# Two blocks of cross-attention, each followed by top-two routed expert layers

A Trainium2 kernel in raw Bass, and a series of changes to it. Each change is traced through the code, then its result is given.

The kernel runs two blocks over 2048 rows held in `x_res`, each with a projection, an attention, a routing and an expert phase. Sync and gpsimd issue the DMAs; the tensor engine multiplies into PSUM; the scalar and vector engines evacuate, normalise, exponentiate and combine. Queries and keys are cut into parts, kept in DRAM and restacked into `q_stack` and `k_stack`; routed rows are scattered into `slot_in`, processed per 128-row slot tile with the weights of that tile's expert, and gathered back from `slot_out`. Most buffers come in pairs indexed by `u`, and every order between engines is an explicit semaphore count, mostly one set per block in `B[l]`. The asserts give `NC` = 4 chunks and `T` = 16 tiles.

## The inputs

The reference program's inputs, by name, type and shape:

~~~text
x: float32 [8, 256, 256]
ctx_1024: float32 [8, 256, 256]
L0_xattn_in_proj_w: float32 [768, 256]
L0_xattn_in_proj_b: float32 [768]
L0_xattn_out_w: float32 [256, 256]
L0_xattn_out_b: float32 [256]
L0_ffn_router_w: float32 [16, 256]
L0_ffn_gate_up_w: float32 [16, 256, 512]
L0_ffn_down_w: float32 [16, 256, 256]
L0_ffn_shared_gate_w: float32 [512, 256]
L0_ffn_shared_up_w: float32 [512, 256]
L0_ffn_shared_down_w: float32 [256, 512]
L1_xattn_Wq: float32 [256, 256]
L1_xattn_bq: float32 [256]
L1_xattn_Wk: float32 [256, 256]
L1_xattn_bk: float32 [256]
L1_xattn_Wv: float32 [256, 256]
L1_xattn_bv: float32 [256]
L1_xattn_Wo: float32 [256, 256]
L1_xattn_bo: float32 [256]
L1_ffn_W_router: float32 [256, 8]
L1_ffn_b_router: float32 [8]
L1_ffn_W1: float32 [8, 256, 1024]
L1_ffn_b1: float32 [8, 1024]
L1_ffn_W2: float32 [8, 1024, 256]
L1_ffn_b2: float32 [8, 256]
~~~

## The kernel

This version passes the check below. Parts that the changes do not touch are left out, as marked.

~~~python
from contextlib import ExitStack
import concourse.bass as bass
from concourse import mybir
def xattn_moe_program(nc, a, out):
    F32, BF16, F16 = mybir.dt.float32, mybir.dt.bfloat16, mybir.dt.float16
    U32, I32 = mybir.dt.uint32, mybir.dt.int32
    ALU, ACT, AX = mybir.AluOpType, mybir.ActivationFunctionType, mybir.AxisListType
    ds = bass.ds
    P = 128
    N, D = a["x"].shape
    T = N // P
    KD = D // P
    TC = 4
    CW = TC * P
    NC = T // TC
    H, HD = 16, 16
    HB = P // HD
    PARTS = 3
    QK = [(0, 0), (0, 1), (1, 0), (1, 1), (0, 2), (2, 0)]
    KR = len(QK) * HD
    SCALE = float(HD) ** -0.5
    EPS = 1e-5
    V1 = HD + 1
    KV = [1, 2]
    NE = [16, 8]
    NS = [48, 39]
    GROUPS = 2
    SH = 512
    SHB = SH // P
    UPW = [512, 1024]
    HK = [2, 8]
    WCOL = [KD * UPW[l] + HK[l] * D for l in range(2)]
    PIECES = 16
    PER = [PIECES // e for e in NE]
    PCOL = [WCOL[l] // PER[l] for l in range(2)]
    AHEAD = 5
    WS = 64.0
    HS = [64.0, 1.0]
    PASSES = [(0, 0), (1, 0), (0, 1)]
    assert all(s * P >= 2 * N + (e - 1) * (P - 1) for s, e in zip(NS, NE))
    STEPS = lambda n: [1 << i for i in range((n - 1).bit_length())]
    ctx = ExitStack()
    with ctx:
        def sb(name, shape, dt=F32):
            return ctx.enter_context(nc.sbuf_tensor(name, shape, dt))
        def sem(name):
            return ctx.enter_context(nc.semaphore(name))
        def dram(name, shape, dt):
            return nc.dram_tensor(name, shape, dt, kind="Internal").ap()
# ... lines 50 to 62 left out
        QRING = 2 * CW
# ... lines 64 to 67 left out
        FREE = [keep_at[l] // PCOL[l] for l in range(2)]
# ... lines 69 to 130 left out
        bank = ctx.enter_context(nc.psum_tensor("bank", [P, 8, 512], F32))
# ... lines 132 to 144 left out
        def block_sems(l):
            names = """w_in var_ready sd_ready xn_ready bo_added k_mm v_mm tr_mm q_mm kf_ready xT_ready qf_ready
# ... lines 147 to 151 left out
                w_hi w_lo xt_mm rows_hi rowsT_ready up_mm hid_a hidT_ready dn_mm y_ready x_ffn""".split()
            s = {n: sem(f"{n}_{l}") for n in names}
            s["ctx_in"] = [sem(f"ctx_in{u}_{l}") for u in range(2)]
            s["v_in"] = [sem(f"v_in{u}_{l}") for u in range(2)]
            if l == 0:
                s["hid_v"] = sem("hid_v_0")
            s["w_staged"] = [sem(f"w_staged{u}_{l}") for u in range(AHEAD + 1 if l else 2)]
            for n in ("rows_in", "y_stored") + (("b1_in", "b2_in") if l else ()):
                s[n] = [sem(f"{n}{u}_{l}") for u in range(2)]
            s["gathered"] = [sem(f"gathered{g}_{l}") for g in range(GROUPS)]
            return s
        B = [block_sems(l) for l in range(2)]
        sh = {n: sem(f"sh_{n}") for n in ("w_in", "xT_kept", "gu_mm", "act", "hid", "d_mm", "x")}
        class Steps:
            def __init__(self, eng, s, start=0):
                self.eng, self.sem, self.start, self.n = eng, s, start, 0
            def then(self, ins):
                self.n += 1
                ins.then_inc(self.sem, 1)
                self.eng.wait_ge(self.sem, self.start + self.n)
        def after(eng, s, count):
            if not (isinstance(count, int) and count <= 0):
                eng.wait_ge(s, count)
        def in_pairs(eng, n, step):
            step(0, 0)
            step(1, 1)
            with eng.Fori(1, n // 2) as j:
                for u in range(2):
                    step(j * 2 + u, u)
        def in_all_pairs(eng, n, step):
            step(0, 0)
            step(1, 1)
            with eng.Fori(1, n // 2 - 1) as j:
                for u in range(2):
                    step(j * 2 + u, u)
            for i in range(n // 2 * 2 - 2, n):
                step(i, i % 2)
        def least(x, top):
            return min(x, top) if isinstance(x, int) else x
        block = ctx.enter_context(nc.Block())
        @block.sync
        def _(sp):
            def load_attention_weights(l):
# ... lines 195 to 203 left out
                sp.dma_start(router_w[:, :, 0:NE[l]],
                             a[f"router_w{l}"].rearrange("(k p) e -> p k e", p=P)).then_inc(s["w_in"], 16)
                sp.dma_start(router_b[:, 0:NE[l]], a[f"router_b{l}"].to_broadcast([P, NE[l]])).then_inc(s["w_in"], 16)
            def store_parts(parts_d, c, parts, s_stored):
                sp.dma_start(parts_d[ds(c, 1)].rearrange("o p s m t -> p (o s m t)"),
                             parts.rearrange("p s m t -> p (s m t)")).then_inc(s_stored, 16)
            def stack(dst, parts_d, c, which, column, s_in):
                src = parts_d[ds(c, 1)].rearrange("o (h r) s m t -> r (o s m) h t", r=HD)
                for b, pair in enumerate(QK):
                    for m in range(KD):
                        sp.dma_start(dst[HD * b:HD * (b + 1), HB * m:HB * (m + 1), ds(column, CW)],
                                     src[:, pair[which] * KD + m]).then_inc(s_in, 16)
            def project(l):
                s = B[l]
                def step(c, u):
                    after(sp, s["v_mm"], c - 1)
                    sp.dma_start(ctxT[u], a["ctxT"].rearrange("(k p) t -> p k t", p=P)[:, :, ds(c * CW, CW)]).then_inc(s["ctx_in"][u], 16)
                    sp.wait_ge(s["kparts_ready"], c + 1)
                    store_parts(k_parts_d[l], c, k_parts, s["k_stored"])
                    sp.wait_ge(s["k_stored"], c * 16 + 16)
                    stack(k_stack, k_parts_d[l], c, 1, c * CW, s["k_in"])
                    sp.wait_ge(s["qparts_ready"], c + 1)
                    store_parts(q_parts_d[l], c, q_parts, s["q_stored"])
                    sp.wait_ge(s["q_stored"], c * 16 + 16)
                in_pairs(sp, NC, step)
            def attend(l):
                s = B[l]
                KW = KV[l]
                def load_queries(c):
                    if not (isinstance(c, int) and c < 2):
                        sp.wait_ge(s["sc_mm"], (c - 1) * TC * 2 * KW)
                    after(sp, s["q_in"], c * len(QK) * KD * 16)
                    stack(q_stack, q_parts_d[l], c, 0, (c % 2) * CW, s["q_in"])
                def load_values(i, u):
                    after(sp, s["pv_mm"], 2 * (i - 1))
                    first = i if KW == 1 else (i // 2) * 2
                    sp.dma_start(v_tile[u][:, 0:KW].rearrange("p k h c -> p (k h c)"),
                                 v_all[:, ds(first, KW)].rearrange("p k h c -> p (k h c)")).then_inc(s["v_in"][u], 16)
                def place_shift(i):
                    sp.wait_ge(s["nm_ready"], i + 1)
                    sp.dma_start(q_stack[KR:KR + 1, :, ds((i % (2 * TC)) * P, P)], neg_maxT[:]).then_inc(s["shift_in"], 16)
                load_queries(0)
                sp.wait_ge(s["v_ready"], NC)
# ... lines 247 to 260 left out
            def route(l):
# ... lines 262 to 265 left out
                def step(c, u):
                    sp.wait_ge(s["xn_ready"], NC + c + 1)
                    sp.dma_start(xn_all[l][:, ds(c * TC, TC)].rearrange("p t d -> p (t d)"),
                                 xn[u].rearrange("p t d -> p (t d)")).then_inc(s["xn_kept"], 16)
                    sp.wait_ge(s["xn_kept"], c * 16 + 16)
                    if l == 0:
                        sp.wait_ge(s["xT_ready"], NC + c + 1)
                        sp.dma_start(xnT_all[:, :, ds(c * CW, CW)], xnT[u]).then_inc(sh["xT_kept"], 16)
                        sp.wait_ge(sh["xT_kept"], c * 16 + 16)
                in_pairs(sp, NC, step)
# ... lines 276 to 285 left out
                def step(e, u):
                    after(sp, s["w_lo"], e - 1)
                    first = KD * UPW[0]
                    sp.dma_start(staged0[u][:, 0:first].rearrange("p (k n) -> p k n", k=KD),
                                 up[ds(e, 1)].rearrange("o (k p) n -> p (o k) n", p=P)).then_inc(s["w_staged"][u], 16)
                    sp.dma_start(staged0[u][:, first:WCOL[0]].rearrange("p (k n) -> p k n", k=HK[0]),
                                 dn[ds(e, 1)].rearrange("o (k p) n -> p (o k) n", p=P)).then_inc(s["w_staged"][u], 16)
                in_pairs(sp, PIECES, step)
            def load_weights1(lo, hi):
                s = B[1]
                for q in range(lo, hi):
# ... lines 297 to 299 left out
                    if q > AHEAD or stager[q] >= 0:
                        sp.wait_ge(s["w_lo"], max(stager[q], q - AHEAD - 1) + 1)
                    w, k = (a["exp_up1"], KD) if q % 2 == 0 else (a["exp_dn1"], HK[1])
                    sp.dma_start(staged1[q].rearrange("p (k n) -> p k n", k=k),
                                 w[q // 2].rearrange("(k p) n -> p k n", p=P)).then_inc(s["w_staged"][q % (AHEAD + 1)], 16)
            def experts(l):
                s, S = B[l], NS[l]
                sp.wait_ge(s["routed"], 3)
                sp.wait_ge(s["w_lo"], PIECES)
                def step(i, u):
                    if l == 1:
                        e = sp.value_load(expert[0:1, ds(i, 1)], min_val=0, max_val=NE[l] - 1)
                        after(sp, s["hid_a"], (i - 1) * 2)
                        sp.dma_start(b1_col[u], a["exp_b1"][ds(e, 1)].rearrange("o p k -> p (o k)")).then_inc(s["b1_in"][u], 16)
                    if not (isinstance(i, int) and i < 2):
                        store_rows(i - 2, u)
                    if l == 1:
                        sp.dma_start(b2_row[u], a["exp_b2"][ds(e, 1)].to_broadcast([P, D])).then_inc(s["b2_in"][u], 16)
                def store_rows(i, u):
                    sp.wait_ge(s["y_ready"], i + 1)
                    sp.dma_start(slot_out[l][ds(i * P, P), :], y_rows[u]).then_inc(s["y_stored"][u], 16)
                in_all_pairs(sp, S, step)
                for i in range(S - 2, S):
                    store_rows(i, i % 2)
            sp.dma_start(x_res[:], a["x"].rearrange("(t p) d -> p t d", p=P)).then_inc(once["inputs_in"], 16)
            sp.dma_start(consts[:], a["consts"]).then_inc(once["inputs_in"], 16)
            for l in range(2):
                load_attention_weights(l)
                if l == 0:
                    sp.wait_ge(once["zeros_set"], 1)
                    sp.dma_start(slot_in.rearrange("(p r) d -> p (r d)", p=P).rearrange("p (r w) -> p r w", w=512),
                                 zeros.rearrange("p (o w) -> p o w", o=1).to_broadcast([P, NS[0] * D // 512, 512])).then_inc(once["slots_zeroed"], 16)
                else:
                    sp.wait_ge(B[0]["x_ffn"], T)
                project(l)
                attend(l)
# ... lines 336 to 341 left out
                experts(l)
            sp.wait_ge(B[1]["x_ffn"], T)
            sp.dma_start(out.rearrange("(t p) d -> p t d", p=P), x_res[:]).then_inc(once["out_stored"], 16)
            sp.wait_ge(once["out_stored"], 16)
        @block.tensor
        def _(pe):
            mm, tr = nc.tensor.matmul, nc.tensor.transpose
            def project(l):
                s = B[l]
                pe.wait_ge(s["w_in"], 6 * 16)
                if l:
                    pe.wait_ge(B[0]["y_ready"], NS[0])
                def step(c, u):
                    pe.wait_ge(s["ctx_in"][u], (c // 2 + 1) * 16)
# ... lines 356 to 379 left out
            def attend(l):
                s = B[l]
                KW = KV[l]
                NM = 4 * KW
                HM = H // NM
                NP = 2 * KW
                keys = lambda i: i * P if KW == 1 else (i // 2) * (2 * P)
                def maxima(i, lo, hi):
                    if lo == 0:
                        pe.wait_ge(s["q_in"], (i // TC + 1) * len(QK) * KD * 16)
                    for m in range(lo, hi):
                        after(pe, s["max_read"], i * NM + m - 1)
                        for hh in range(HM):
                            h = m * HM + hh
                            last = mm(mx[m % 2][:, hh * KW * P:(hh + 1) * KW * P], q_stack[0:KR, h, ds((i % (2 * TC)) * P, P)],
                                      k_stack[0:KR, h, ds(keys(i), KW * P)], start=True, stop=True)
                        last.then_inc(s["max_mm"], 1)
                def turn_maxima(i, u):
                    pe.wait_ge(s["max_read"], (i + 1) * NM)
                    after(pe, s["norm_done"], i - 1)
                    after(pe, s["nm_ready"], i)
                    tr(misc[0:H, 0:P], neg_max[u][:], ident).then_inc(s["nmt_mm"], 1)
                def scores(i, p):
# ... lines 403 to 406 left out
                    for hh in range(8):
                        h = half * 8 + hh
                        last = mm(sc[p % 2][:, hh // 4, (hh % 4) * P:(hh % 4 + 1) * P], k_stack[0:KR + 1, h, ds(keys(i) + kv * P, P)],
                                  q_stack[0:KR + 1, h, ds((i % (2 * TC)) * P, P)], start=True, stop=True)
                    last.then_inc(s["sc_mm"], 1)
                def values(i, u, half):
                    if half == 0:
# ... lines 414 to 442 left out
                def step(i, u):
                    first, final = isinstance(i, int) and i == 0, isinstance(i, int) and i == T - 1
                    for p in range(NP):
                        scores(i, p)
                        if not final:
                            maxima(i + 1, 2 * p, 2 * p + 2)
                        if p == 0 and not first:
                            turn_back(i - 1)
                    values(i, u, 0)
                    if not final:
                        turn_maxima(i + 1, 1 - u)
                    if not first:
                        turn_attention(i - 1)
                    values(i, u, 1)
                    if not first:
                        project_out(i - 1)
                pe.wait_ge(s["k_in"], NC * len(QK) * KD * 16)
                pe.wait_ge(s["ones_set"], 2)
                pe.wait_ge(s["xT_ready"], NC)
                pe.wait_ge(s["kf_ready"], NC)
# ... lines 463 to 473 left out
                def step(c, u):
                    pe.wait_ge(s["xn_ready"], NC + c + 1)
                    pe.wait_ge(s["xT_ready"], NC + c)
                    for t in range(TC):
                        for k in range(KD):
                            last = tr(trT[:, k, t * P:(t + 1) * P], xn[u][:, t, k * P:(k + 1) * P], ident)
                    last.then_inc(s["tr_mm"], 1)
                    pe.wait_ge(s["xT_ready"], NC + c + 1)
                    after(pe, s["lg_ready"], c - 1)
                    for t in range(TC):
                        for k in range(KD):
                            last = mm(rP[u][:, t * E:(t + 1) * E], xnT[u][:, k, t * P:(t + 1) * P], router_w[:, k, 0:E],
                                      start=k == 0, stop=k == KD - 1)
                    last.then_inc(s["r_mm"], 1)
# ... lines 488 to 499 left out
                def step(c, u):
                    for m in range(SHB):
                        after(pe, sh["hid"], c * SHB + m - 1)
                        for k in range(KD):
                            last = mm(sgP[m % 2], sh_gate[:, k, m * P:(m + 1) * P], xnT_all[:, k, ds(c * CW, CW)], start=k == 0, stop=k == KD - 1)
                        last.then_inc(sh["gu_mm"], 1)
                        for k in range(KD):
                            last = mm(suP[m % 2], sh_up[:, k, m * P:(m + 1) * P], xnT_all[:, k, ds(c * CW, CW)], start=k == 0, stop=k == KD - 1)
                        last.then_inc(sh["gu_mm"], 1)
                    pe.wait_ge(sh["hid"], (c + 1) * SHB)
                    after(pe, sh["x"], c)
                    for t in range(TC):
                        for k in range(SHB):
                            last = mm(sdP[:, t // 2, (t % 2) * D:(t % 2 + 1) * D], sh_hid[u][:, k, t * P:(t + 1) * P], sh_down[:, k],
                                      start=k == 0, stop=k == SHB - 1)
                    last.then_inc(sh["d_mm"], 1)
                in_pairs(pe, NC, step)
            def experts(l):
                s, S = B[l], NS[l]
                UB, KW = UPW[l] // P, HK[l]
                if l == 0:
                    pe.wait_ge(sh["hid"], NC * SHB)
                    pe.wait_ge(sh["x"], NC)
                else:
                    pe.wait_ge(s["xT_ready"], 2 * NC)
                    pe.wait_ge(s["lg_ready"], NC)
                pe.wait_ge(s["routed"], 3)
                pe.wait_ge(s["w_lo"], PIECES)
                def experts_of(i, n):
                    return nc.values_load_multi_w_load_instructions(expert[0:1, ds(i, n)], engines=[mybir.EngineType.PE],
                                                                    min_val=0, max_val=NE[l] - 1)[1]
                def weights(e, second, part, lo, n):
                    piece, lo = (e, lo + second * KD * UPW[0]) if l == 0 else (e * 2 + second, lo)
                    return wts[l][:, ds(piece * 2 + part, 1), lo:lo + n].rearrange("p o c -> p (o c)")
                def may_turn(i, u):
                    pe.wait_ge(s["rows_in"][u], (i // 2 + 1) * 16)
                    after(pe, s["rowsT_ready"], i - 1)
                def turn_rows(i, u):
                    for k in range(KD):
                        last = tr(rowsTP[u][:, k * P:(k + 1) * P], rows[u][:, k * P:(k + 1) * P], ident)
                    last.then_inc(s["xt_mm"], 1)
                def may_multiply(i):
                    pe.wait_ge(s["rowsT_ready"], i + 1)
                    if l == 0:
                        after(pe, s["hid_v"], i - 1)
                    else:
                        after(pe, s["hid_a"], (i - 1) * 2)
                def first_product(e, u):
                    for m in range(UB):
                        n = 0
                        for w, x in PASSES:
                            for k in range(KD):
                                last = mm(upP[u][:, m // (UB // 2), m % (UB // 2) * P:(m % (UB // 2) + 1) * P],
                                          weights(e, 0, w, k * UPW[l] + m * P, P), rowsT[u][x][:, k],
                                          start=n == 0, stop=n == len(PASSES) * KD - 1)
                                n += 1
                        if m % (UB // 2) == UB // 2 - 1:
                            last.then_inc(s["up_mm"], 1)
                def second_product(i, e, u):
                    after(pe, s["y_ready"], i - 1)
                    n = 0
                    for half in range(2 if l else 1):
                        pe.wait_ge(s["hidT_ready"], i * (4 if l else 2) + 2 * half + 2)
                        for k in range(half * 4, min(half * 4 + 4, KW)):
                            for w, x in PASSES:
                                last = mm(yP[u], hidT[u][x][:, k], weights(e, 1, w, k * D, D),
                                          start=n == 0, stop=n == len(PASSES) * KW - 1)
                                n += 1
                    last.then_inc(s["dn_mm"], 1)
                def step(i, u):
                    left = S - 1 - i if isinstance(i, int) else S
                    if u == 0:
                        loaded[:] = experts_of(i, 3 if left > 1 else left + 1)
                    e = loaded[u]
                    if left > 0:
                        e_next = loaded[u + 1]
                        may_multiply(i + 1)
                        if left > 1:
                            may_turn(i + 2, u)
                            turn_rows(i + 2, u)
                        first_product(e_next, 1 - u)
                    second_product(i, e, u)
                loaded = []
                for i in range(2):
                    may_turn(i, i)
                    turn_rows(i, i)
                may_multiply(0)
                first_product(experts_of(0, 1)[0], 0)
                in_all_pairs(pe, S, step)
            pe.wait_ge(once["inputs_in"], 32)
            for l in range(2):
                project(l)
                attend(l)
                route(l)
                dispatch(l)
                if l == 0:
                    shared()
                experts(l)
        @block.scalar
        def _(act):
            fn = nc.scalar.activation
            def project(l):
                s = B[l]
                def step(c, u):
                    act.wait_ge(s["var_ready"], c + 1)
                    fn(std[:], var_eps[:], ACT.Sqrt).then_inc(s["sd_ready"], 1)
                    act.wait_ge(s["k_mm"], c + 1)
                    after(act, s["kparts_ready"], c)
                    for m in range(KD):
                        last = fn(kf[:, m], kP[:, m], ACT.Identity, bias=bqk[:, 1, m:m + 1])
                    last.then_inc(s["kf_ready"], 1)
                    act.wait_ge(s["tr_mm"], c + 1)
                    after(act, s["q_mm"], c - 1)
                    fn(xnT[u], trT, ACT.Copy).then_inc(s["xT_ready"], 1)
                    act.wait_ge(s["q_mm"], c + 1)
                    after(act, s["qparts_ready"], c)
                    for m in range(KD):
                        last = fn(qf[:, m], qP[:, m], ACT.Identity, bias=bqk[:, 0, m:m + 1])
                    last.then_inc(s["qf_ready"], 1)
                in_pairs(act, NC, step)
            def attend(l):
                s = B[l]
                KW = KV[l]
                NP = 2 * KW
                def step(i, u):
                    first = isinstance(i, int) and i == 0
                    for p in range(NP):
                        half = p // KW
                        act.wait_ge(s["sc_mm"], i * NP + p + 1)
                        if KW == 1:
                            after(act, s["pv_mm"], 2 * (i - 2) + half + 1)
                            dst = probs[2 * u + half]
                        else:
                            after(act, s["pv_mm"], 2 * (i - 1) + half + 1)
                            dst = probs[p]
                        fn(dst.rearrange("p (b w) -> p b w", b=2), sc[p % 2], ACT.Exp, scale=SCALE).then_inc(s["exp_done"], 1)
                    if not first:
                        copy_attention(i - 1)
                    act.wait_ge(s["pv_mm"], 2 * (i + 1))
                    after(act, s["ott_mm"], i)
                    fn(att_raw[:], attP, ACT.Copy).then_inc(s["raw_ready"], 1)
# ... lines 641 to 650 left out
                def step(c, u):
                    act.wait_ge(s["var_ready"], NC + c + 1)
                    fn(std[:], var_eps[:], ACT.Sqrt).then_inc(s["sd_ready"], 1)
                    act.wait_ge(s["tr_mm"], NC + c + 1)
                    after(act, s["r_mm"], c - 1)
                    if l == 0:
                        after(act, sh["xT_kept"], (c - 1) * 16)
                    fn(xnT[u], trT, ACT.Copy).then_inc(s["xT_ready"], 1)
                    if l:
                        cut_all_high1(c, c + 1)
# ... lines 661 to 666 left out
            def make_gates(l):
                s = B[l]
                act.wait_ge(s["routed"], 1)
                if l == 0:
                    fn(gates[:], top[:, :, 0:2], ACT.Sigmoid).then_inc(s["gates_ready"], 1)
                else:
                    fn(gap[:], gap[:], ACT.Exp).then_inc(s["gates_ready"], 1)
            def shared():
                assert NC * SHB == PIECES and FREE[0] >= PIECES // 2
                act.wait_ge(B[0]["x_att"], T)
                def step(c, u):
                    if u == 0 and not (isinstance(c, int) and c < 2):
                        act.wait_ge(B[0]["scattered"], 2 * T * 16)
                    for m in range(SHB):
                        act.wait_ge(sh["gu_mm"], (c * SHB + m) * 2 + 1)
                        after(act, sh["hid"], c * SHB + m - 1)
                        fn(hid[:, (m % 2) * 512:(m % 2 + 1) * 512], sgP[m % 2], ACT.Silu).then_inc(sh["act"], 1)
                        cut_high(0, c * SHB + m, m % 2)
# ... lines 685 to 692 left out
            def cut_all_high1(lo, hi):
                s = B[1]
                for q in range(lo, hi):
                    before = [r for r in range(q) if FREE[1] - 1 - r % AHEAD == q and r < AHEAD + 3]
                    if before:
                        act.wait_ge(s["w_lo"], before[-1] + 1)
                    if q == FREE[1]:
                        act.wait_ge(s["scattered"], 2 * T * 16)
                    cut_high(1, q, q % 2)
            def row_parts(l, i, u):
                s = B[l]
                act.wait_ge(s["xt_mm"], i + 1)
                after(act, s["up_mm"], 2 * (i - 1))
                fn(rowsT[u][0].rearrange("p k t -> p (k t)"), rowsTP[u], ACT.Copy).then_inc(s["rows_hi"], 1)
            def experts0():
                s, S = B[0], NS[0]
                def step(i, u):
                    if not (isinstance(i, int) and i + 2 >= S):
                        row_parts(0, i + 2, u)
                    if not (isinstance(i, int) and i + 1 >= S):
                        gate(i + 1, 1 - u)
# ... lines 714 to 723 left out
                def step(i, u):
                    if not (isinstance(i, int) and i + 2 >= S):
                        row_parts(1, i + 2, u)
                    if not (isinstance(i, int) and i + 1 >= S):
                        hidden(i + 1, 1 - u)
# ... lines 729 to 756 left out
        def _(dve):
            v = nc.vector
            own = [Steps(dve, B[l]["step"]) for l in range(2)]
            def normalise(l, c, u, chain, n, free):
# ... lines 761 to 765 left out
                chain.then(last)
                v.tensor_scalar(var_eps[:], mean_var[:, :, 1], EPS, None, ALU.add).then_inc(B[l]["var_ready"], 1)
                dve.wait_ge(B[l]["sd_ready"], n + 1)
                chain.then(v.reciprocal(rstd[:], std[:]))
# ... lines 770 to 774 left out
            def project(l):
# ... lines 776 to 781 left out
                def step(c, u):
                    chain = Steps(dve, s["chunk_step"], c * 9)
                    normalise(l, c, u, chain, c,
                              lambda: after(dve, s["tr_mm"], c - 1))
                    dve.wait_ge(s["kf_ready"], c + 1)
                    after(dve, s["k_stored"], c * 16)
                    cut(kf, k_parts, chain, s["kparts_ready"])
                    dve.wait_ge(s["v_mm"], c + 1)
                    for t in range(TC):
                        last = v.tensor_tensor(v_all[:, ds(c * TC + t, 1), :, 0:HD].rearrange("p o h d -> p (o h) d"),
                                               vP[:, t // 2, (t % 2) * D:(t % 2 + 1) * D].rearrange("p (h d) -> p h d", h=H),
                                               bvo[:, 0].rearrange("p (h d) -> p h d", h=H), ALU.add)
                    last.then_inc(s["v_ready"], 1)
                    dve.wait_ge(s["qf_ready"], c + 1)
                    after(dve, s["q_stored"], c * 16)
                    cut(qf, q_parts, chain, s["qparts_ready"])
                dve.wait_ge(s["w_in"], 6 * 16)
                dve.wait_ge(s["ones_set"], 1)
                in_pairs(dve, NC, step)
            def attend(l):
                s = B[l]
                KW = KV[l]
                NM = 4 * KW
                HM = H // NM
                def maxima(i, u, lo, hi):
                    after(dve, s["nmt_mm"], i - 1)
                    for m in range(lo, hi):
                        dve.wait_ge(s["max_mm"], i * NM + m + 1)
                        v.tensor_reduce(neg_max[u][:, m * HM:(m + 1) * HM], mx[m % 2].rearrange("p (h k) -> p h k", h=HM),
                                        AX.X, ALU.max, negate=True).then_inc(s["max_read"], 1)
# ... lines 812 to 815 left out
                def divide(i):
# ... lines 817 to 821 left out
                    v.tensor_tensor(att[:].rearrange("p (h d) -> p h d", h=H), sums[:, :, 0:HD],
                                    inv_den[:].to_broadcast([P, H, HD]), ALU.mult).then_inc(s["norm_done"], 1)
                def add(i):
                    dve.wait_ge(s["op_mm"], i + 1)
                    x = x_res[:, ds(i, 1)].rearrange("p o d -> p (o d)")
                    v.tensor_tensor(x, misc[:, 0:D], x, ALU.add).then_inc(s["x_att"], 1)
                def step(i, u):
                    first, final = isinstance(i, int) and i == 0, isinstance(i, int) and i == T - 1
                    if not final:
                        maxima(i + 1, 1 - u, 0, NM // 2)
                    if not first:
                        divide(i - 1)
                    if not final:
                        maxima(i + 1, 1 - u, NM // 2, NM)
                        keep_maxima(i + 1)
                    if not first:
                        add(i - 1)
                dve.wait_ge(s["qf_ready"], NC)
                v.memset(attP, 0.0).then_inc(s["v_ready"], 1)
                dve.wait_ge(s["bo_added"], NC)
                maxima(0, 0, 0, NM)
                keep_maxima(0)
                in_all_pairs(dve, T, step)
                divide(T - 1)
                add(T - 1)
            def route(l):
                s, E = B[l], NE[l]
                def step(c, u):
                    def free():
                        dve.wait_ge(s["tr_mm"], NC + c - 1)
                        after(dve, s["xn_kept"], (c - 1) * 16)
                    chain = Steps(dve, s["chunk_step"], NC * 9 + c * 3)
                    normalise(l, c, u, chain, NC + c, free)
                    if l:
                        cut_low(1, c, u)
                    dve.wait_ge(s["r_mm"], c + 1)
                    v.tensor_tensor(logits[:, ds(c * TC, TC), 0:E], rP[u][:, 0:TC * E].rearrange("p (t e) -> p t e", t=TC),
                                    router_b[:, 0:E].rearrange("p (o e) -> p o e", o=1).to_broadcast([P, TC, E]),
                                    ALU.add).then_inc(s["lg_ready"], 1)
                dve.wait_ge(s["x_att"], T)
                if l:
# ... lines 863 to 866 left out
            def dispatch(l):
# ... lines 868 to 889 left out
                chain.then(v.tensor_tensor(h2, over_t(iota_e[:, 0:E]), idx_f[:, 1].to_broadcast([P, T, E]), ALU.is_equal))
                v.tensor_tensor(ha, h1, h2, ALU.add).then_inc(s["routed"], 1)
                if l:
                    for q in range(NC, NC + 2):
# ... lines 894 to 920 left out
                for i, h in enumerate((h1, h2)):
                    chain.then(v.tensor_tensor(cn, h, other, ALU.mult))
                    chain.then(v.reduce_sum(slot_f[:, i], cn, axis=AX.X))
                v.tensor_copy(slot[:], slot_f[:]).then_inc(s["routed"], 1)
                if l == 1:
                    dve.wait_ge(s["gates_ready"], 1)
# ... lines 927 to 930 left out
            def shared():
                def step(c, u):
                    for m in range(SHB):
                        dve.wait_ge(sh["gu_mm"], (c * SHB + m) * 2 + 2)
                        dve.wait_ge(sh["act"], c * SHB + m + 1)
                        if m == 0:
                            after(dve, sh["d_mm"], c - 1)
                        v.tensor_tensor(sh_hid[u][:, m], suP[m % 2], hid[:, (m % 2) * 512:(m % 2 + 1) * 512], ALU.mult).then_inc(sh["hid"], 1)
                        cut_low(0, c * SHB + m, m % 2)
                    dve.wait_ge(sh["d_mm"], c + 1)
                    x = x_res[:, ds(c * TC, TC)].rearrange("p (b t) d -> p b (t d)", b=2)
                    v.tensor_tensor(x, sdP, x, ALU.add).then_inc(sh["x"], 1)
                in_pairs(dve, NC, step)
            def cut_low(l, q, u):
                s = B[l]
                dve.wait_ge(s["w_hi"], q + 1)
                high, low = (wts[l][:, ds(q * 2 + part, 1)].rearrange("p o c -> p (o c)") for part in range(2))
                v.scalar_tensor_tensor(out=low, in0=staged1[q] if l else staged0[u], scalar=WS, in1=high, op0=ALU.mult, op1=ALU.subtract).then_inc(s["w_lo"], 1)
            def row_parts(l, i, u):
                s = B[l]
# ... lines 951 to 958 left out
            def keep_result(l, i, u):
# ... lines 960 to 962 left out
                if l == 0:
                    v.tensor_scalar(y_rows[u], yP[u], 1 / (WS * HS[0]), None, ALU.mult).then_inc(s["y_ready"], 1)
                else:
                    dve.wait_ge(s["b2_in"][u], (i // 2 + 1) * 16)
                    v.scalar_tensor_tensor(out=y_rows[u], in0=yP[u], scalar=1 / (WS * HS[1]), in1=b2_row[u],
                                           op0=ALU.mult, op1=ALU.add).then_inc(s["y_ready"], 1)
            def experts(l):
                s, S = B[l], NS[l]
                def hidden0(i, u):
# ... lines 972 to 974 left out
                    v.scalar_tensor_tensor(out=hid[:, 0:D], in0=upP[u][:, 1, 0:D], scalar=HS[0] / WS, in1=gate_act[u],
                                           op0=ALU.mult, op1=ALU.mult).then_inc(s["hid_v"], 1)
                    dve.wait_ge(s["hid_v"], i + 1)
                    after(dve, s["dn_mm"], i - 1)
# ... lines 979 to 987 left out
                def step(i, u):
                    if not (isinstance(i, int) and i + 2 >= S):
                        row_parts(l, i + 2, u)
                    if not (isinstance(i, int) and i + 1 >= S):
                        hidden(i + 1, 1 - u)
                    keep_result(l, i, u)
                row_parts(l, 0, 0)
                row_parts(l, 1, 1)
                hidden(0, 0)
                in_all_pairs(dve, S, step)
            def combine(l):
                s = B[l]
                chain = own[l]
                dve.wait_ge(s["gates_ready"], 1)
                for g in range(GROUPS):
                    dve.wait_ge(s["gathered"][g], 2 * T // GROUPS * 16)
                    for i in range(2):
                        for t in range(g * T // GROUPS, (g + 1) * T // GROUPS):
                            last = v.scalar_tensor_tensor(out=x_res[:, t], in0=y_got[:, t, i], scalar=gates[:, t, i:i + 1],
                                                          in1=x_res[:, t], op0=ALU.mult, op1=ALU.add)
                            if i == 1:
                                last.then_inc(s["x_ffn"], 1)
                        if i == 0:
                            chain.then(last)
            dve.wait_ge(once["inputs_in"], 32)
            for l in range(2):
                if l:
                    dve.wait_ge(B[0]["x_ffn"], T)
                project(l)
                attend(l)
                route(l)
                dispatch(l)
                if l == 0:
                    shared()
                else:
                    for q in range(NC + 2, PIECES):
                        cut_low(1, q, q % 2)
                experts(l)
                combine(l)
        @block.gpsimd
        def _(pool):
            pool.memset(zeros, 0.0).then_inc(once["zeros_set"], 1)
            for l in range(2):
                s = B[l]
                if l:
                    pool.wait_ge(B[0]["x_ffn"], T)
                pool.wait_ge(once["zeros_set"], 1)
                pool.memset(v_all, 1.0).then_inc(s["ones_set"], 1)
                pool.wait_ge(s["ones_set"], 1)
                pool.memset(k_stack[KR:KR + 1], 1.0).then_inc(s["ones_set"], 1)
                pool.wait_ge(s["ones_set"], 2)
                pool.wait_ge(s["w_in"], 6 * 16)
                def add_bias(c, u):
                    pool.wait_ge(s["xn_ready"], c + 1)
                    x = x_res[:, ds(c * TC, TC)]
                    pool.tensor_tensor(x, x, bvo[:, 1:2].to_broadcast([P, TC, D]), ALU.add).then_inc(s["bo_added"], 1)
                in_pairs(pool, NC, add_bias)
                pool.wait_ge(once["slots_zeroed"], 16)
                pool.wait_ge(s["xn_kept"], NC * 16)
                pool.wait_ge(s["routed"], 3)
                for t in range(T):
                    for i in range(2):
                        pool.indirect_dma_start(slot_in, bass.IndirectOffsetOnAxis(ap=slot[:, i, t:t + 1], axis=0),
                                                xn_all[l][:, t], None).then_inc(s["scattered"], 16)
                pool.wait_ge(s["scattered"], 2 * T * 16)
                pool.wait_ge(s["w_lo"], PIECES)
                def load_rows(i, u):
                    after(pool, s["xt_mm"], i - 1)
                    pool.dma_start(rows[u], slot_in[ds(i * P, P), :]).then_inc(s["rows_in"][u], 16)
                in_all_pairs(pool, NS[l], load_rows)
                for u in range(2):
                    pool.wait_ge(s["y_stored"][u], (NS[l] + 1 - u) // 2 * 16)
                for g in range(GROUPS):
                    for t in range(g * T // GROUPS, (g + 1) * T // GROUPS):
                        for i in range(2):
                            pool.indirect_dma_start(y_got[:, t, i], None, slot_out[l],
                                                    bass.IndirectOffsetOnAxis(ap=slot[:, i, t:t + 1], axis=0)).then_inc(s["gathered"][g], 16)
def kernel(**inputs):
    import numpy as np
    import concourse.bacc as bacc
    from concourse import mybir as mb
    from concourse.bass_utils import run_bass_kernel_spmd as run
    g = {k: np.asarray(v) for k, v in inputs.items()}
    shape = g["x"].shape
    d = shape[-1]
    p = 128
    c = np.zeros((p, 3 * p + 32 + 48), np.float32)
    c[:, 0:p] = np.eye(p)
    c[:, p:2 * p] = np.arange(p)[:, None] < np.arange(p)[None, :]
    c[:, 2 * p:3 * p] = 1
    c[:, 3 * p:3 * p + 16] = np.arange(16)
    c[:, 3 * p + 16:3 * p + 32] = p * np.arange(16)
    c[:, 3 * p + 32:] = np.arange(48)
    cols = lambda b: b.reshape(2, p).T
    w0, b0 = g["L0_xattn_in_proj_w"], g["L0_xattn_in_proj_b"]
    arrays = {
        "x": g["x"].reshape(-1, d), "ctxT": g["ctx_1024"].reshape(-1, d).T, "consts": c,
        "att_w0": np.concatenate([w0[0:d].T, w0[d:2 * d].T, w0[2 * d:].T, g["L0_xattn_out_w"].T]),
        "att_w1": np.concatenate([g[f"L1_xattn_W{n}"].T for n in "qkvo"]),
        "bqk0": np.concatenate([cols(b0[0:d]), cols(b0[d:2 * d])], 1),
        "bqk1": np.concatenate([cols(g["L1_xattn_bq"]), cols(g["L1_xattn_bk"])], 1),
        "bvo0": np.stack([b0[2 * d:], g["L0_xattn_out_b"]]), "bvo1": np.stack([g["L1_xattn_bv"], g["L1_xattn_bo"]]),
        "router_w0": g["L0_ffn_router_w"].T, "router_w1": g["L1_ffn_W_router"],
        "router_b0": np.zeros((1, 16), np.float32), "router_b1": g["L1_ffn_b_router"][None],
        "sh_gate": g["L0_ffn_shared_gate_w"].T, "sh_up": g["L0_ffn_shared_up_w"].T, "sh_down": g["L0_ffn_shared_down_w"].T,
        "exp_up0": g["L0_ffn_gate_up_w"], "exp_dn0": g["L0_ffn_down_w"],
# ... lines 1094 to 1098 left out
    aps = {k: nc.dram_tensor(f"in_{k}", v.shape, mb.dt.from_np(v.dtype), kind="ExternalInput").ap() for k, v in arrays.items()}
    out = nc.dram_tensor("out", (shape[0] * shape[1], d), mb.dt.float32, kind="ExternalOutput").ap()
# ... lines 1101 to 1104 left out
~~~

## The check

Each version is built for the chip and then run in the instruction-level simulator with its race detector on. The run must end, and the outputs must be finite and agree with the reference within bounds. A version can fail by a data race (a PSUM bank conflict among them), a semaphore race, a deadlock, NaN or inf, wrong values, a read of memory that it has not written, or a refusal by the build. The simulator fills memory that was never written with NaN and refuses most reads of bytes that still belong to an earlier tile.

## Change 1, to the kernel above

~~~diff
--- before.py
+++ after.py
@@ -158,7 +158,7 @@
             s["w_staged"] = [sem(f"w_staged{u}_{l}") for u in range(AHEAD + 1 if l else 2)]
             for n in ("rows_in", "y_stored") + (("b1_in", "b2_in") if l else ()):
                 s[n] = [sem(f"{n}{u}_{l}") for u in range(2)]
-            s["gathered"] = [sem(f"gathered{g}_{l}") for g in range(GROUPS)]
+            s["gathered"] = [sem(f"gathered{g}_{l}") for g in range(2)]
             return s
         B = [block_sems(l) for l in range(2)]
         sh = {n: sem(f"sh_{n}") for n in ("w_in", "xT_kept", "gu_mm", "act", "hid", "d_mm", "x")}
@@ -178,6 +178,9 @@
             with eng.Fori(1, n // 2) as j:
                 for u in range(2):
                     step(j * 2 + u, u)
+        def in_chunks(step):
+            for c in range(NC):
+                step(c, c % 2)
         def in_all_pairs(eng, n, step):
             step(0, 0)
             step(1, 1)
@@ -213,14 +216,29 @@
                     for m in range(KD):
                         sp.dma_start(dst[HD * b:HD * (b + 1), HB * m:HB * (m + 1), ds(column, CW)],
                                      src[:, pair[which] * KD + m]).then_inc(s_in, 16)
+            def load_queries(l, c):
+                s = B[l]
+                if not (isinstance(c, int) and c < 2):
+                    sp.wait_ge(s["sc_mm"], (c - 1) * TC * 2 * KV[l])
+                after(sp, s["q_in"], c * len(QK) * KD * 16)
+                sp.wait_ge(s["q_stored"], c * 16 + 16)
+                stack(q_stack, q_parts_d[l], c, 0, (c % 2) * CW, s["q_in"])
             def project(l):
                 s = B[l]
-                def step(c, u):
+                def load_context(c, u):
                     after(sp, s["v_mm"], c - 1)
                     sp.dma_start(ctxT[u], a["ctxT"].rearrange("(k p) t -> p k t", p=P)[:, :, ds(c * CW, CW)]).then_inc(s["ctx_in"][u], 16)
+                def step(c, u):
+                    if c + 1 < NC:
+                        load_context(c + 1, 1 - u)
+                    else:
+                        if l:
+                            sp.wait_ge(B[0]["x_ffn"], T)
+                        load_queries(l, 0)
                     sp.wait_ge(s["kparts_ready"], c + 1)
                     store_parts(k_parts_d[l], c, k_parts, s["k_stored"])
                     sp.wait_ge(s["k_stored"], c * 16 + 16)
+                    sp.wait_ge(s["k_in"], (c * len(QK) * KD + 1) * 16)
                     stack(k_stack, k_parts_d[l], c, 1, c * CW, s["k_in"])
                     sp.wait_ge(s["qparts_ready"], c + 1)
                     store_parts(q_parts_d[l], c, q_parts, s["q_stored"])
~~~

The change prefetches each ctxT chunk one step ahead in the sync queue's project, issues the first load_queries there, adds a k_in wait before each k_stack stack, and fixes the gathered semaphores at two. Two things are to be checked: whether k_in can reach (c * len(QK) * KD + 1) * 16 before chunk c's own stack, and whether chunk 0 of ctxT is loaded so that ctx_in[0] rises.

`stack` issues one DMA per entry of `QK` and per `m`, each adding 16: with `KD` = 2 that is 12 DMAs, or 192 per chunk. Ahead of chunk c's own stack the earlier chunks' stacks have given `k_in` 192c, while the new `sp.wait_ge(s["k_in"], (c * len(QK) * KD + 1) * 16)` asks for 192c + 16. At chunk 0 it asks for 16 in front of the DMAs that would supply it.

The queue stops before that line. `in_pairs` opens with `step(0, 0)`, whose `load_context(c + 1, 1 - u)` loads chunk 1 and raises `ctx_in[1]`. Slot 0 is first filled by `step(1, 1)`, with chunk 2. Step 0 then waits for `kparts_ready` of 1.

The tensor engine starts chunk 0 at `pe.wait_ge(s["ctx_in"][u], (c // 2 + 1) * 16)`, needing 16 on `ctx_in[0]`, which is 0. The scalar engine therefore stays at `act.wait_ge(s["k_mm"], c + 1)`, and the vector engine at `dve.wait_ge(s["kf_ready"], c + 1)`, ahead of the `cut` that raises `kparts_ready`. Sync waits on the vector engine, and that chain leads back to sync.

Verdict: it deadlocks.

Result: the version deadlocked.

~~~text
DeadlockException: Deadlock detected!
simulate(): machine quiescent with 59 timeline(s) still parked — deadlock:
  core 0 I-11030: parked on SemWait { wait: SyncWait { sync_type: semaphore, id: 107, ant_name: Some("xn_ready_0"), wait_mode: sem_ge_imm, wait_value: Some(2), wait_reg: None }, receive_overhead_ns: 35 }
  core 0 I-11032: parked on DeviceAcquire { device: Engine { engine: Pool, component: WAIT_STAGE }, role: OTHER, parts: DeviceParts { mask: 65535, mode: 0 } }
  core 0 I-1238: parked on DeviceAcquire { device: Engine { engine: PE, component: WAIT_STAGE }, role: OTHER, parts: DeviceParts { mask: 65535, mode: 0 } }
  core 0 I-1238: parked on SemWait { wait: SyncWait { sync_type: semaphore, id: 160, ant_name: Some("ctx_in0_0"), wait_mode: sem_ge_imm, wait_value: Some(16), wait_reg: None }, receive_overhead_ns: 29 }
[cut]
~~~

## Change 2, to the kernel above

~~~diff
--- before.py
+++ after.py
@@ -306,7 +306,13 @@
                 s, S = B[l], NS[l]
                 sp.wait_ge(s["routed"], 3)
                 sp.wait_ge(s["w_lo"], PIECES)
+                sp.wait_ge(s["scattered"], 2 * T * 16)
+                def load_rows(i, u):
+                    after(sp, s["xt_mm"], i - 1)
+                    sp.dma_start(rows[u], slot_in[ds(i * P, P), :]).then_inc(s["rows_in"][u], 16)
                 def step(i, u):
+                    if not (isinstance(i, int) and i >= S - 2):
+                        load_rows(i + 2, u)
                     if l == 1:
                         e = sp.value_load(expert[0:1, ds(i, 1)], min_val=0, max_val=NE[l] - 1)
                         after(sp, s["hid_a"], (i - 1) * 2)
@@ -318,6 +324,8 @@
                 def store_rows(i, u):
                     sp.wait_ge(s["y_ready"], i + 1)
                     sp.dma_start(slot_out[l][ds(i * P, P), :], y_rows[u]).then_inc(s["y_stored"][u], 16)
+                load_rows(0, 0)
+                load_rows(1, 1)
                 in_all_pairs(sp, S, step)
                 for i in range(S - 2, S):
                     store_rows(i, i % 2)
@@ -525,9 +533,8 @@
                     pe.wait_ge(s["lg_ready"], NC)
                 pe.wait_ge(s["routed"], 3)
                 pe.wait_ge(s["w_lo"], PIECES)
-                def experts_of(i, n):
-                    return nc.values_load_multi_w_load_instructions(expert[0:1, ds(i, n)], engines=[mybir.EngineType.PE],
-                                                                    min_val=0, max_val=NE[l] - 1)[1]
+                def expert_of(i):
+                    return pe.value_load(expert[0:1, ds(i, 1)], min_val=0, max_val=NE[l] - 1)
                 def weights(e, second, part, lo, n):
                     piece, lo = (e, lo + second * KD * UPW[0]) if l == 0 else (e * 2 + second, lo)
                     return wts[l][:, ds(piece * 2 + part, 1), lo:lo + n].rearrange("p o c -> p (o c)")
@@ -568,23 +575,20 @@
                     last.then_inc(s["dn_mm"], 1)
                 def step(i, u):
                     left = S - 1 - i if isinstance(i, int) else S
-                    if u == 0:
-                        loaded[:] = experts_of(i, 3 if left > 1 else left + 1)
-                    e = loaded[u]
+                    e = expert_of(i)
                     if left > 0:
-                        e_next = loaded[u + 1]
+                        e_next = expert_of(i + 1)
                         may_multiply(i + 1)
                         if left > 1:
                             may_turn(i + 2, u)
                             turn_rows(i + 2, u)
                         first_product(e_next, 1 - u)
                     second_product(i, e, u)
-                loaded = []
                 for i in range(2):
                     may_turn(i, i)
                     turn_rows(i, i)
                 may_multiply(0)
-                first_product(experts_of(0, 1)[0], 0)
+                first_product(expert_of(0), 0)
                 in_all_pairs(pe, S, step)
             pe.wait_ge(once["inputs_in"], 32)
             for l in range(2):
@@ -1049,12 +1053,6 @@
                     for i in range(2):
                         pool.indirect_dma_start(slot_in, bass.IndirectOffsetOnAxis(ap=slot[:, i, t:t + 1], axis=0),
                                                 xn_all[l][:, t], None).then_inc(s["scattered"], 16)
-                pool.wait_ge(s["scattered"], 2 * T * 16)
-                pool.wait_ge(s["w_lo"], PIECES)
-                def load_rows(i, u):
-                    after(pool, s["xt_mm"], i - 1)
-                    pool.dma_start(rows[u], slot_in[ds(i * P, P), :]).then_inc(s["rows_in"][u], 16)
-                in_all_pairs(pool, NS[l], load_rows)
                 for u in range(2):
                     pool.wait_ge(s["y_stored"][u], (NS[l] + 1 - u) // 2 * 16)
                 for g in range(GROUPS):
~~~

The change moves load_rows from the gpsimd queue to the sync queue and has the tensor engine load each expert index singly through expert_of. Two things are to be checked: whether load_rows, behind its scattered and xt_mm waits, keeps every reuse of rows and slot_in ordered without blocking store_rows, and whether each product in step gets its own slot tile's index from expert_of.

Sync waits for `scattered` of 2 * 16 * 16 = 512, all 32 scatters, before reading `slot_in`. `load_rows(i, u)` waits for `xt_mm` of i - 1, so tile i - 2, the previous holder of `rows[u]`, has been transposed. For 48 slots the calls cover tiles 0 to 47; for 39 the tail step 36 loads tile 38. Block 1's scatters stand behind `pool.wait_ge(B[0]["x_ffn"], T)`, which follows gathers, stores and products of every block 0 tile, so those loads have landed, and their tiles have been transposed before block 1's loads, which wait for those scatters, reuse `rows`.

In sync's step i, the load of tile i + 2 needs `xt_mm` of i + 1, and `store_rows(i - 2, u)` needs `y_ready` of i - 1. The tensor engine's step i - 2 issues `turn_rows` for tile i before its `second_product`, and matmuls complete in program order. The load's wait is thus met before the store's own, and holds no store back.

`expert_of(i)` reads column i of `expert` after `routed` reaches 3. Step i passes it to `second_product(i, e, u)` and `expert_of(i + 1)` to tile i + 1's `first_product`; `expert_of(0)` serves the opening product. Each tile's two products use its own column.

Verdict: it passes the check.

Result: the version passed the check.

## Change 3, to the kernel above

~~~diff
--- before.py
+++ after.py
@@ -841,6 +841,7 @@
                 dve.wait_ge(s["bo_added"], NC)
                 maxima(0, 0, 0, NM)
                 keep_maxima(0)
+                maxima(1, 1, 0, NM)
                 in_all_pairs(dve, T, step)
                 divide(T - 1)
                 add(T - 1)
@@ -995,24 +996,22 @@
                 row_parts(l, 1, 1)
                 hidden(0, 0)
                 in_all_pairs(dve, S, step)
-            def combine(l):
+            def combine(l, g):
                 s = B[l]
                 chain = own[l]
                 dve.wait_ge(s["gates_ready"], 1)
-                for g in range(GROUPS):
-                    dve.wait_ge(s["gathered"][g], 2 * T // GROUPS * 16)
-                    for i in range(2):
-                        for t in range(g * T // GROUPS, (g + 1) * T // GROUPS):
-                            last = v.scalar_tensor_tensor(out=x_res[:, t], in0=y_got[:, t, i], scalar=gates[:, t, i:i + 1],
-                                                          in1=x_res[:, t], op0=ALU.mult, op1=ALU.add)
-                            if i == 1:
-                                last.then_inc(s["x_ffn"], 1)
-                        if i == 0:
-                            chain.then(last)
+                dve.wait_ge(s["gathered"][g % 2], (g // 2 + 1) * 2 * T // GROUPS * 16)
+                for i in range(2):
+                    for t in range(g * T // GROUPS, (g + 1) * T // GROUPS):
+                        last = v.scalar_tensor_tensor(out=x_res[:, t], in0=y_got[:, t, i], scalar=gates[:, t, i:i + 1],
+                                                      in1=x_res[:, t], op0=ALU.mult, op1=ALU.add)
+                        if i == 1:
+                            last.then_inc(s["x_ffn"], 1)
+                    if i == 0:
+                        chain.then(last)
+                dve.wait_ge(s["x_ffn"], (g + 1) * T // GROUPS)
             dve.wait_ge(once["inputs_in"], 32)
             for l in range(2):
-                if l:
-                    dve.wait_ge(B[0]["x_ffn"], T)
                 project(l)
                 attend(l)
                 route(l)
@@ -1023,7 +1022,8 @@
                     for q in range(NC + 2, PIECES):
                         cut_low(1, q, q % 2)
                 experts(l)
-                combine(l)
+            for g in range(GROUPS):
+                combine(1, g)
         @block.gpsimd
         def _(pool):
             pool.memset(zeros, 0.0).then_inc(once["zeros_set"], 1)
~~~

The change adds a maxima(1, 1, 0, NM) call ahead of the vector engine's attention loop, makes combine handle one group per call, and calls it for block 1 after the layer loop. Two things are to be checked: whether B[0]["x_ffn"] still reaches the T that other queues wait for, and whether each mx result is reduced exactly once, so that max_read matches the tensor engine's counts.

`combine(l, g)` takes `s = B[l]`, and the calls left are `combine(1, g)` for g = 0 and 1. Each adds 8 to `B[1]["x_ffn"]`, whereas `sp.wait_ge(B[0]["x_ffn"], T)` and `pool.wait_ge(B[0]["x_ffn"], T)` still ask for 16 that `combine` no longer supplies. That fault lies at the entry to block 1; block 0's attention is met first.

There `KV[0]` = 1, so `NM` = 4 and `HM` = 4. The new call reduces groups 0 to 3 of tile 1 into `neg_max[1]`. Then `step(0, 0)` calls `maxima(i + 1, 1 - u, 0, NM // 2)` and `maxima(i + 1, 1 - u, NM // 2, NM)`: same tile, same buffer, `max_mm` counts already passed.

The tensor engine's group m of tile 1 waits for `max_read` of 4 + m - 1. So `max_mm` of 8 proves `max_read` of 6, which covers groups 0 and 1 only. The repeated group 2 rewrites columns 8 to 11 of `neg_max[1]` with nothing proving the first write finished: a race. The repeated group 0 also reads `mx[0]`, which now holds group 2, and `max_read` runs four ahead of the tensor engine's guards.

Verdict: it fails with a data race.

Result: the version failed with a data race.

~~~text
RaceCondition: Single-core race (core 0)
WRITE(neg_max1) without proper synchronization with prior op WRITE(neg_max1) which is DVE instruction #113, but this WRITE is only synchronized with DVE instructions through #112.
Prior Instruction I-9559 : DVE TensorReduce wait:S[max_mm_0]>=7 out=[dt.float32@neg_max1_set+8:[[16, 128], [1, 4]]] in=[dt.float32@bank_set:[[4096, 128], [128, 4], [1, 128]]] op=AluOpType.max axis=AxisListType.X negate=True  update:S[max_read_0]++1
Current Instruction I-9567 : DVE TensorReduce wait:S[max_mm_0]>=7 out=[dt.float32@neg_max1_set+8:[[16, 128], [1, 4]]] in=[dt.float32@bank_set:[[4096, 128], [128, 4], [1, 128]]] op=AluOpType.max axis=AxisListType.X negate=True  update:S[max_read_0]++1
~~~
